# A change to a kernel

A Trainium2 kernel in raw Bass. Each change is traced through the code before it is run; then its result is given, and at the end why.

## The inputs

From the reference program:

~~~python
kernel_name = 'mk_decoder_postln_d1_seqx_r4_37e981'
~~~

The reference program's inputs, by name, type and shape:

~~~text
x: float32 [16, 128, 256]
ctx_512: float32 [16, 128, 128]
itok_BxS2xS_0_7: int32 [16, 128, 128]
L0_attn_W_q: float32 [512, 256]
L0_attn_W_k: float32 [512, 256]
L0_attn_W_v: float32 [256, 256]
L0_attn_W_alpha_w: float32 [512, 256]
L0_attn_W_alpha_b: float32 [512]
L0_attn_W_o: float32 [256, 256]
L0_xattn_proj_in: float32 [8, 512, 256]
L0_xattn_proj_out: float32 [8, 256, 512]
L0_ffn_w1_w: float32 [1024, 256]
L0_ffn_w1_s: float32 [1024]
L0_ffn_w2_w: float32 [1024, 256]
L0_ffn_w2_s: float32 [1024]
L0_ffn_h1_w: float32 [1024, 1024]
L0_ffn_h1_s: float32 [1024]
L0_ffn_h2_w: float32 [1024, 1024]
L0_ffn_h2_s: float32 [1024]
L0_ffn_w3_w: float32 [256, 1024]
L0_ffn_w3_s: float32 [256]
~~~

## The kernel

This version passes the check below. Parts that the changes do not touch are left out, as marked.

~~~python
import math
from contextlib import ExitStack
import numpy as np
import concourse.bass as bass
from concourse import mybir
F32 = mybir.dt.float32
F32R = mybir.dt.float32r
I32 = mybir.dt.int32
ALU = mybir.AluOpType
ACT = mybir.ActivationFunctionType
AX_X = mybir.AxisListType.X
RMAX = bass.bass_isa.ReduceOp.max
P = 128
B, S, D = 16, 128, 256
H, DH = 8, 64
HD = H * DH
E, DX = 8, 512
F = 1024
DC, XC, FC = D // P, DX // P, F // P
J = 4
G = B // J
N = J * S
WP = 3 * HD + D
WX = DC * DX + XC * D
WF = 2 * DC * F + 2 * FC * F + FC * D
PIECE = 512
LN_EPS = 1e-5
EPS = 1e-8
SCALE = 1.0 / math.sqrt(DH)
LOWEST = -3.0e38
IDLE = 16
WARM = 8
VANISH = EPS * 2.0 ** -26
RAISED = 2.0 ** 40
PIECES = WF // PIECE
assert S == P and B * H == P and WF % PIECE == 0 and PIECES == 2 * (2 * 8 + 6)
def decoder_kernel(nc, x, xT, wproj, wo, wv_rows, wo_rows, alpha_b, ctx, itok, wx, wffn, ffn_s, w3_s, out):
    with ExitStack() as stack:
        base = [16512]
        def region(nbytes):
            at = base[0]
            base[0] += nbytes
            return at
        def at(name, offset, shape, dt=F32):
            return nc.alloc_sbuf_tensor_at(name, [P, *shape], dt, offset=offset)
        def at_r(name, offset, shape):
            return at(name, offset, shape, F32R)
        def both(name, offset, shape):
            return at(name + "_r", offset, shape, F32R), at(name + "_f", offset, shape)
        def sem(name):
            return stack.enter_context(nc.semaphore(name))
        o_x, o_xh, o_xl = region(B * D * 4), region(B * D * 4), region(B * D * 4)
        o_w, o_ha, o_hb = region(WF * 4), region(2 * FC * N * 4), region(2 * FC * N * 4)
        x_tok = at("x_tok", o_x, [B, D])
        xT_hi = at_r("xT_hi", o_xh, [DC, B * S])
        xT_lo = at_r("xT_lo", o_xl, [DC, B * S])
        def small(name, shape, dt=F32):
            return at(name, region(-(-4 * math.prod(shape) // 32) * 32), shape, dt)
        gates, ident, scales, neq = small("gates", [B, E]), small("ident", [P]), small("scales", [4, FC]), small("neq", [PIECES])
        expert_no = small("expert_no", [E])
        bn, mv, var_eps = small("bn", [J, 6]), small("mv", [J, 2]), small("var_eps", [J])
# ... lines 62 to 113 left out
        bank = [stack.enter_context(nc.psum_tensor(f"bank{i}", [P, 512], F32)) for i in range(8)]
        v_dram = nc.dram_tensor("v_dram", (B, S, D), F32, kind="Internal").ap()
        r_dram = nc.dram_tensor("r_dram", (P, S, D), F32, kind="Internal").ap()
# ... lines 117 to 187 left out
        s_xn_ok = sem("xn_ok")
        s_xT_mm = sem("xT_mm")
        s_xThi_ok = sem("xThi_ok")
        s_xTlo_ok = sem("xTlo_ok")
        s_up_mm = sem("up_mm")
        s_relu_ok = sem("relu_ok")
        s_hlo_ok = sem("hlo_ok")
# ... lines 195 to 197 left out
        s_wxlo_ok = sem("wxlo_ok")
# ... lines 199 to 205 left out
        s_f_mv = sem("f_mv")
        s_f_ve = sem("f_ve")
        s_f_rstd = sem("f_rstd")
        s_f_xn = sem("f_xn")
        s_f_keep = sem("f_keep")
        s_f_T = sem("f_T")
        s_f_xhi = sem("f_xhi")
        s_f_xlo = sem("f_xlo")
        s_f_first = sem("f_first")
        s_f_mm = sem("f_mm")
        s_l_out = sem("l_out")
        s_f_silu = sem("f_silu")
        s_f_hf = sem("f_hf")
        s_f_hi = sem("f_hi")
        s_f_lo = sem("f_lo")
        s_e_y = sem("e_y")
        s_e_mul = sem("e_mul")
        s_e_add = sem("e_add")
        s_e_bn = sem("e_bn")
        s_e_mv = sem("e_mv")
        s_e_ve = sem("e_ve")
        s_e_rstd = sem("e_rstd")
        s_e_xo = sem("e_xo")
        wp_in = [sem(f"wp_in{n}") for n in range(4)]
        stage_in = [sem(f"stage_in{u}") for u in range(2)]
        wx_in = [[sem(f"wx_in{e}"), sem(f"wx_out{e}")] for e in range(2)]
        s_out_done = sem("out_done")
        block = stack.enter_context(nc.Block())
        def groups(eng, body, *more):
            with eng.Fori(0, G - 1) as g:
                body(g, False, *more)
            body(G - 1, True, *more)
        def groups_behind(eng, body):
            body(0, True, False)
            with eng.Fori(1, G - 1) as g:
                body(g, False, False)
            body(G - 1, False, True)
        def steps(eng, step):
            with eng.Fori(0, G - 1) as g:
                step(g, True)
            step(G - 1, False)
        def pairs_of_experts(eng, body):
            with eng.Fori(1, E // 2 - 1) as p:
                body(p, False)
            body(E // 2 - 1, True)
        IN, OUT = slice(0, DC * DX), slice(DC * DX, WX)
        COLS = {"q": (0, HD), "k": (HD, HD), "a": (2 * HD, HD), "v": (3 * HD, D)}
        UBANK = [bank[i] for i in (6, 7, 1, 2)]
        def row_products_dma(sp_, rows, done):
            with sp_.Fori(0, D) as i:
                sp_.wait_ge(s_fall_row, done + i + 1)
                sp_.dma_start(w_row[:, :], rows[bass.ds(i, 1), :].rearrange("o d -> (o d)").partition_broadcast(P)
                              ).then_inc(s_fall_rowin, 16)
        def step_path_dma(sp_):
            sp_.wait_ge(s_fall_x, 1)
            sp_.dma_start(x_tok[:, :, :], x.rearrange("b t d -> t b d")).then_inc(s_fall_x, 16)
            row_products_dma(sp_, wv_rows, 0)
            sp_.wait_ge(s_fall_step, 1)
            sp_.dma_start(v_dram.rearrange("b t d -> t b d"), v_rows[:, :, :]).then_inc(s_fall_v, 16)
            sp_.wait_ge(s_fall_v, 16)
            with sp_.Fori(0, S) as t:
                sp_.wait_ge(s_fall_step, t + 1)
                sp_.dma_start(v_now[:, :], v_dram[:, bass.ds(t, 1), :].rearrange("b o d -> b (o d)").unsqueeze(1).to_broadcast([B, H, D])
                              ).then_inc(s_fall_vin, 16)
                sp_.wait_ge(s_fall_r, t + 1)
                sp_.dma_start(r_dram[:, bass.ds(t, 1), :].rearrange("p o d -> p (o d)"), r_now[:, :]).then_inc(s_fall_rin, 16)
            sp_.wait_ge(s_fall_rin, 16 * S + 16)
            with sp_.Fori(0, B) as b:
                sp_.wait_ge(s_fall_sum, b + 1)
                sp_.dma_start(r_heads[:, :, :], r_dram[bass.ds(b * H, H)].rearrange("h t d -> t h d")).then_inc(s_fall_rin, 16)
            sp_.wait_ge(s_fall_sum, B + 1)
            row_products_dma(sp_, wo_rows, D + 1)
        def row_products(dve, dst, src, done):
            dve.sem_inc(s_fall_row, 1)
            with dve.Fori(0, D) as i:
                dve.wait_ge(s_fall_rowin, (done + i) * 16 + 16)
                for b in range(B):
                    last = dve.scalar_tensor_tensor(out=w_scratch[:, b], in0=src[:, b], scalar=1.0, in1=w_row[:, :], op0=ALU.mult, op1=ALU.mult,
                                                    accum_out=dst[:, b, bass.ds(i, 1)])
                last.then_inc(s_fall_row, 1)
            dve.wait_ge(s_fall_row, done // D * (D + 1) + D + 1)
        def step_path(dve):
            dve.wait_ge(s_u_out, B + 4)
            dve.sem_inc(s_fall_x, 1)
            dve.wait_ge(s_fall_x, 17)
            row_products(dve, v_rows, x_tok, 0)
            for b in range(B):
                dve.tensor_scalar(sgn[:, 0:D], v_rows[:, b], 0.0, 2 * EPS, ALU.is_ge, ALU.mult).then_inc(s_fall_sgn, 1)
                dve.wait_ge(s_fall_sgn, 2 * b + 1)
                dve.scalar_tensor_tensor(out=v_rows[:, b], in0=sgn[:, 0:D], scalar=EPS, in1=v_rows[:, b],
                                         op0=ALU.subtract, op1=ALU.add).then_inc(s_fall_sgn, 1)
                dve.wait_ge(s_fall_sgn, 2 * b + 2)
            dve.sem_inc(s_fall_step, 1)
            dve.sem_inc(s_fall_rin, 16)
            dve.sem_inc(s_fall_sum, 1)
            dve.memset(r_now[:, :], 0.0)
            with dve.Fori(0, S) as t:
# ... lines 303 to 334 left out
        def _(sp_):
            def load_first(e):
                for i, part in enumerate((IN, OUT)):
                    sp_.dma_start(wx_raw[:, e, part], wx[e, :, part]).then_inc(wx_in[e][i], 16)
# ... lines 339 to 354 left out
            sp_.dma_start(wo_raw[:, :, :], wo).then_inc(s_wo_in, 16)
            sp_.dma_start(x_tok[:, :, :], x.rearrange("b t d -> t b d")).then_inc(s_xtok_in, 16)
            sp_.dma_start(scales[:, :, :], ffn_s).then_inc(s_small_in, 16)
            load_first(1)
# ... lines 359 to 364 left out
            def load_expert(e, expert, units):
                sp_.wait_ge(s_up_mm, units * XC)
                sp_.dma_start(wx_raw[:, e, IN], wx[bass.ds(expert, 1), :, IN].rearrange("e p w -> p (e w)")).then_inc(wx_in[e][0], 16)
                sp_.wait_ge(s_down_mm, (units + 2) * J)
                sp_.dma_start(wx_raw[:, e, OUT], wx[bass.ds(expert, 1), :, OUT].rearrange("e p w -> p (e w)")).then_inc(wx_in[e][1], 16)
            load_expert(0, 2, 7)
            def pair(p, last):
                for u in range(8):
                    if not last or u < 6:
                        for i in range(2):
                            n = ((p - 1) * 8 + u) * 2 + i
                            sp_.wait_ge(s_stage_used, n + 1)
                            sp_.dma_start(stage[:, i], wffn[:, bass.ds(n * PIECE, PIECE)]).then_inc(stage_in[i], 16)
                    if u == 0:
                        load_expert(1, p * 2 + 1, p * 8)
                    if u == 4 and not last:
                        load_expert(0, p * 2 + 2, p * 8 + 4)
            pairs_of_experts(sp_, pair)
            sp_.wait_ge(s_up_mm, E * G * XC)
            sp_.dma_start(s3_b[:, :], w3_s.partition_broadcast(P)).then_inc(s_s3_in, 16)
            sp_.wait_ge(s_wide_f, 1)
# ... lines 386 to 390 left out
            with sp_.Fori(0, B - J) as t:
                sp_.wait_ge(s_e_xo, t + 1)
                sp_.dma_start(out[bass.ds(t, 1)].rearrange("b t d -> t (b d)"), x_tok[:, bass.ds(t, 1)].rearrange("p o d -> p (o d)")
                              ).then_inc(s_out_done, 16)
            for t in range(B - J, B):
                sp_.wait_ge(s_e_xo, t + 1)
                sp_.dma_start(out[t], x_tok[:, t]).then_inc(s_out_done, 16)
            sp_.wait_ge(s_out_done, 16 * B)
        @block.gpsimd
        def _(pool):
            pool.memset(ident[:, :], 0.0).then_inc(s_const_ok, 1)
            pool.memset(neghalf[:, :], -0.5)
            pool.memset(ones[:, :], 1.0)
            for e in range(E):
                pool.memset(expert_no[:, e:e + 1], float(e))
            pool.wait_ge(s_const_ok, 1)
            pool.affine_select(out=ident[:, :], in_=ident[:, :], compare_op=ALU.not_equal, fill=1.0, base=0,
                               pattern=[[-1, P]], channel_multiplier=1).then_inc(s_const_ok, 1)
            pool.wait_ge(s_const_ok, 2)
            def low_half(t):
                pool.wait_ge(s_xs_hi_ok, t + 1)
                tile = lambda x_: x_[:, bass.ds(t, 1)].rearrange("p o c s -> p (o c) s")
                pool.tensor_tensor(tile(xs_lo), tile(x0T), tile(xs_hi).bitcast(F32), ALU.subtract).then_inc(s_xs_lo_ok, 1)
            def low_v(n, g, c):
                pool.wait_ge(s_vhi_ok, n + 1)
                cols = bass.ds(g * N, N)
                pool.tensor_tensor(vT_lo[:, c, cols], vp[:, c], vT_hi[:, c, cols].bitcast(F32), ALU.subtract).then_inc(s_vlo_ok, 1)
            for j in range(J):
                low_half(j)
# ... lines 420 to 442 left out
            def expert_low(e, n):
                for c in range(4):
                    pool.wait_ge(s_wxhi_ok, n * 4 + c + 1)
                    a = slice(c * WX // 4, (c + 1) * WX // 4)
                    pool.tensor_tensor(wx_lo[:, e, a], wx_raw[:, e, a], wx_hi[:, e, a].bitcast(F32), ALU.subtract).then_inc(s_wxlo_ok, 1)
            def root(g):
                pool.wait_ge(s_ve_ok, g)
                pool.tensor_tensor(rstd[:, :], var_eps[:, :], neghalf[:, :], ALU.pow).then_inc(s_rstd_ok, 1)
# ... lines 451 to 456 left out
            def step(g, front):
                if front:
                    root(g + 1)
            steps(pool, step)
            expert_low(0, 2)
            def pair(p, last):
                expert_low(1, p * 2 + 1)
                if not last:
                    expert_low(0, p * 2 + 2)
            pairs_of_experts(pool, pair)
            def ln_rstd(sem_in, sem_out, n, a=slice(0, J)):
                pool.wait_ge(sem_in, n)
                pool.tensor_tensor(rstd[:, a], var_eps[:, a], neghalf[:, a], ALU.pow).then_inc(sem_out, 1)
# ... lines 470 to 474 left out
            def ffn(g, last, exact):
                if not last:
                    ln_rstd(s_f_ve, s_f_rstd, g + 2)
                for part in range(3 if last else 1):
                    ln_rstd(s_e_ve, s_e_rstd, g + 1 + part, (slice(0, 2), slice(2, 3), slice(3, 4))[part] if last else slice(0, J))
# ... lines 480 to 482 left out
            with pool.Else():
                groups(pool, ffn, False)
                pool.nop()
        @block.scalar
        def _(act):
# ... lines 488 to 495 left out
            def high_half(t):
                tile = lambda x_: x_[:, bass.ds(t, 1)].rearrange("p o c s -> p (o c) s")
                act.activation(tile(xs_hi), tile(x0T), ACT.Copy).then_inc(s_xs_hi_ok, 1)
            def high_v(n, g, c):
                act.wait_ge(s_v_out, n + 3)
                act.activation(vT_hi[:, c, bass.ds(g * N, N)], vp[:, c], ACT.Copy).then_inc(s_vhi_ok, 1)
                act.wait_ge(s_vsize_ok, n + 2)
                act.activation(v_size[:, :], vp[:, c], ACT.Abs, accum_out=v_sizes[:, bass.ds(n, 1)]).then_inc(s_vsize_ok, 1)
# ... lines 504 to 516 left out
            def absolute(t, r):
                act.wait_ge(s_al_out, t + 3)
                act.wait_ge(s_sp_ok, t + 1)
                act.activation(sp[:, r], al[:, r], ACT.Abs).then_inc(s_abs_ok, 1)
            def exponential(t, r):
                act.wait_ge(s_abs_ok, t + 1)
                act.activation(sp[:, r], sp[:, r], ACT.Exp, scale=-1.0).then_inc(s_exp_ok, 1)
            def logarithm(t, r):
                act.wait_ge(s_exp_ok, t + 1)
                act.activation(sp[:, r], sp[:, r], ACT.Ln, bias=1.0).then_inc(s_ln_ok, 1)
# ... lines 527 to 537 left out
                    act.wait_ge(s_q_mm, t + 1)
                    act.wait_ge(s_qk_ok, t + 1)
                    act.activation(q_sb[:, r], bank[r * 3 + 1][:, :], ACT.Copy).then_inc(s_q_out, 1)
                    if j < J - 1 or not last:
                        logarithm(t, r)
                    if j == J - 2 and last:
                        exponential(t + 1, 1 - r)
                        logarithm(t + 1, 1 - r)
                    if j < J - 1 or not last:
                        act.wait_ge(s_k_mm, t + 1)
                        act.activation(k_sb[:, r], bank[r * 3 + 2][:, :], ACT.Copy).then_inc(s_k_out, 1)
                    if first:
                        act.wait_ge(s_x0T_in, 32)
                        high_half(t + J)
                    at = j - (2 if first else 1)
                    if last:
                        for c in range(DC if j == 1 else 0):
                            high_v(g * DC + c, g, c)
                    elif 0 <= at < DC:
                        high_v(g * DC + at, g, at)
                    elif not first and not last:
                        for part in wx_in[0]:
                            act.wait_ge(part, 16)
                        a = bass.ds(((g - 1) * 2 + j // 3) * (WX // 4), WX // 4)
                        act.activation(wx_hi[:, 0, a], wx_raw[:, 0, a], ACT.Copy).then_inc(s_wxhi_ok, 1)
                    if j == 0 and last:
                        act.wait_ge(s_wo_in, 16)
                        act.activation(wo_hi[:, :, :], wo_raw[:, :, :], ACT.Copy).then_inc(s_wo_hi_ok, 1)
            groups_behind(act, project)
            def expert_high(e, n, parts=range(4)):
                for c in parts:
                    if c % 2 == 0:
                        act.wait_ge(wx_in[e][c // 2], (n - e) * 8 + 16)
                    a = slice(c * WX // 4, (c + 1) * WX // 4)
                    act.activation(wx_hi[:, e, a], wx_raw[:, e, a], ACT.Copy).then_inc(s_wxhi_ok, 1)
            for t in range(2 * J):
                act.wait_ge(s_u_mm, t + 1)
                act.activation(u_sb[:, t], UBANK[t % 4][:, 0:D], ACT.Copy).then_inc(s_u_out, 1)
            act.wait_ge(s_tab_d, 2)
            act.activation(decT[:, :], decT[:, :], ACT.Exp).then_inc(s_tab_exp, 1)
            act.activation(betT[:, :], betT[:, :], ACT.Exp).then_inc(s_tab_exp, 1)
            for t in range(2 * J, B):
                act.wait_ge(s_u_mm, t + 1)
                act.activation(u_sb[:, t], UBANK[t % 4][:, 0:D], ACT.Copy).then_inc(s_u_out, 1)
            expert_high(1, 1)
            def halves_x(g):
                for j in range(J):
                    act.wait_ge(s_xT_mm, g * J + j + 1)
                    act.activation(xT_hi[:, :, bass.ds((g * J + j) * S, S)], bank[4 + j][:, 0:D].rearrange("p (c s) -> p c s", c=DC),
                                   ACT.Copy).then_inc(s_xThi_ok, 1)
            def relu(unit, place, c, b):
                act.wait_ge(s_up_mm, unit * XC + c + 1)
                act.wait_ge(s_down_mm, (unit + 1) * J)
                act.activation(hx_hi[:, place, c], bank[b][:, :], ACT.Relu).then_inc(s_relu_ok, 1)
            def step(g, front):
                for c in range(XC):
                    relu(g * 2 + 1, 1, c, c % 2)
                    if c == 1:
                        if front:
                            halves_x(g + 1)
                        else:
                            expert_high(0, 2, (0, 1))
                for c in range(XC):
                    relu(g * 2 + 2, 0, c, c % 2)
                    if c == 1 and not front:
                        expert_high(0, 2, (2, 3))
            halves_x(0)
            for c in range(XC):
                relu(0, 0, c, 4 + c)
            steps(act, step)
            def keep(n0):
                for j in range(J):
                    act.wait_ge(s_f_xn, n0 + j + 1)
                    act.activation(x_tok[:, bass.ds(n0 + j, 1)].rearrange("p o d -> p (o d)"), xn2[:, j], ACT.Copy).then_inc(s_f_keep, 1)
            def norm2_T(n0, exact, done=s_f_xhi):
                for j in range(J):
                    act.wait_ge(s_f_T, n0 + j + 1)
                    src = bank[4 + j][:, 0:D].rearrange("p (c s) -> p c s", c=DC)
                    dst = (xf_hi if exact else xf_wide)[:, :, j * S:j * S + S]
                    act.activation(dst, src, ACT.Copy).then_inc(done, 1)
            def pair(p, last):
                for u in range(8):
                    if u < 7 or not last:
                        for c in range(XC):
                            relu(p * 8 + u + 1, (u + 1) % 2, c, c % 2)
                    if u == 1:
                        expert_high(1, p * 2 + 1)
                    if u == 5 and not last:
                        expert_high(0, p * 2 + 2)
                    if u == 7 and last:
                        keep(0)
                        norm2_T(0, True)
            pairs_of_experts(act, pair)
            act.wait_ge(s_wide_f, 1)
            wide = act.value_load(wide_flag[0:1, 0:1], min_val=0, max_val=1)
            def high(count, m):
                act.wait_ge(s_f_hf, count + 1 + 4)
                act.activation(ha_hi[:, m], hf[:, m % 3], ACT.Copy).then_inc(s_f_hi, 1)
# ... lines 636 to 662 left out
            with act.Else():
                act.wait_ge(s_f_xlo, J)
                norm2_T(0, False, s_f_first)
                groups(act, ffn, False)
                act.nop()
        @block.tensor
        def _(pe):
            def product(dst, pairs, inc=None):
                for n, (a, b) in enumerate(pairs):
                    mm = pe.matmul(dst, a, b, start=(n == 0), stop=(n == len(pairs) - 1))
                if inc is not None:
                    mm.then_inc(inc, 1)
                return mm
            def three(a_hi, a_lo, b_hi, b_lo):
                return [(a_hi, b_hi), (a_hi, b_lo), (a_lo, b_hi)]
            def values(g):
                pe.wait_ge(s_wp_lo_ok, 4 * DC)
                pe.wait_ge(s_xs_lo_ok, g * J + J)
                for o in range(DC):
                    pe.wait_ge(s_v_out, g * DC + o + 1)
                    a = slice(3 * HD + o * P, 3 * HD + o * P + P)
                    rows = slice(g * J, g * J + J)
                    product(bank[6 + o][:, :].rearrange("p (j s) -> p j s", j=J), [pair for c in range(DC) for pair in three(
                        wp_hi[:, c, a], wp_lo[:, c, a], xs_hi[:, rows, c], xs_lo[:, rows, c])], s_v_mm)
            def project(t, n):
                r = t % 2
                c0, cn = COLS["aqk"[n]]
                pe.wait_ge(s_xs_lo_ok, t + 1)
                pe.wait_ge((s_al_out, s_q_out, s_k_out)[n], t + 1)
                for c in range(DC):
                    for i, (x_, w_) in enumerate(((xs_hi, wp_hi), (xs_lo, wp_hi), (xs_hi, wp_lo))):
                        if t == 0:
                            pe.wait_ge(s_wp_lo_ok if i == 2 else s_wp_hi_ok, n * DC + c + 1)
                        mm = pe.matmul(bank[r * 3 + n][:, :], x_[:, t, c], w_[:, c, c0:c0 + cn],
                                       start=(c == 0 and i == 0), stop=(c == DC - 1 and i == 2))
                mm.then_inc((s_a_mm, s_q_mm, s_k_mm)[n], 1)
            pe.wait_ge(s_const_ok, 2)
            for _ in range(WARM):
                pe.matmul(bank[7][:, 0:P], ident[:, :], ident[:, :], start=True, stop=True)
            for n in range(3):
                project(0, n)
                project(1, n)
            for t in range(1, B - 2):
                for n in range(3 if t > 1 else 0):
                    project(t, n)
                if t % J == (0 if t >= J else 1):
                    values(t // J)
            for t, n in ((B - 2, 0), (B - 1, 0), (B - 2, 1), (B - 2, 2), (B - 1, 1), (B - 1, 2)):
                project(t, n)
            def output(t):
                pe.wait_ge(s_u_out, t + 1)
                pe.wait_ge(s_vlo_ok, t // J * DC + DC + 2)
                a = slice(t * S, t * S + S)
                product(UBANK[t % 4][:, 0:D], [pair for c in range(DC) for pair in three(
                    vT_hi[:, c, a], vT_lo[:, c, a], wo_hi[:, c], wo_lo[:, c])], s_u_mm)
            pe.wait_ge(s_v_out, G * DC + 2)
            pe.wait_ge(s_wo_lo_ok, 1)
            for t in range(2 * J):
                if t == 2:
                    pe.wait_ge(s_q_out, B + 1)
                if t == 3:
                    pe.wait_ge(s_k_out, B + 1)
                output(t)
            pe.wait_ge(s_sp_ok, B + 2)
            pe.transpose(bank[0][:, 0:P], a_tok[:, :, :].rearrange("p b h -> p (b h)"), ident[:, :]).then_inc(s_ba_T, 1)
            pe.wait_ge(s_b_red, B + 2)
            pe.transpose(bank[3][:, 0:P], b_tok[:, :, :].rearrange("p b h -> p (b h)"), ident[:, :]).then_inc(s_ba_T, 1)
            for t in range(2 * J, 3 * J + 1):
                output(t)
            pe.wait_ge(s_chain, 8)
            pe.transpose(bank[0][:, P:2 * P], BT[:, :], ident[:, :]).then_inc(s_B_T, 1)
            output(3 * J + 1)
            pe.wait_ge(s_extremes_ok, 1)
            pe.matmul(bank[3][0:1, P:P + 3], ones[:, :], extremes[:, :], start=True, stop=True).then_inc(s_extremes_T, 1)
            for t in range(3 * J + 2, 4 * J):
                output(t)
            pe.wait_ge(s_c_ok, 1)
            for _ in range(IDLE):
                pe.matmul(bank[0][:, 0:P], ident[:, :], ident[:, :], start=True, stop=True)
            pe.wait_ge(s_u_out, B + 4)
            def turned(g):
                for j in range(J):
                    pe.wait_ge(s_xn_ok, g * J + j + 1)
                    pe.transpose(bank[4 + j][:, 0:P], x_tok[:, g * J + j, 0:P], ident[:, :])
                    pe.transpose(bank[4 + j][:, P:2 * P], x_tok[:, g * J + j, P:2 * P], ident[:, :]).then_inc(s_xT_mm, 1)
            def up(unit, e, g, c, expert, b):
                if c == 0:
                    pe.wait_ge(s_xTlo_ok, g * J + J)
                    pe.wait_ge(s_wxlo_ok, expert * 4 + 2)
                wi_hi = wx_hi[:, e, IN].rearrange("p (c d) -> p c d", c=DC)
                wi_lo = wx_lo[:, e, IN].rearrange("p (c d) -> p c d", c=DC)
                if b < 2 and (unit, c) not in ((1, 0), (1, 1)) if isinstance(unit, int) else b < 2:
                    pe.wait_ge(s_hlo_ok, unit * XC + c + 1)
                a, cols = slice(c * P, c * P + P), (slice(g * N, g * N + N) if isinstance(g, int) else bass.ds(g * N, N))
                product(bank[b][:, :], [pair for i in range(DC) for pair in three(
                    wi_hi[:, i, a], wi_lo[:, i, a], xT_hi[:, i, cols], xT_lo[:, i, cols])], s_up_mm)
            def down(unit, place, e, j, expert):
                wo_h = wx_hi[:, e, OUT].rearrange("p (c d) -> p c d", c=XC)
                wo_l = wx_lo[:, e, OUT].rearrange("p (c d) -> p c d", c=XC)
                if j == 0:
                    pe.wait_ge(s_wxlo_ok, expert * 4 + 4)
                pe.wait_ge(s_gated_ok, unit * J + j + 1)
                a = slice(j * S, j * S + S)
                for c in range(XC):
                    if j == 0:
                        pe.wait_ge(s_hlo_ok, unit * XC + c + 1 + 2)
                    for i, (x_, w_) in enumerate(three(hx_hi[:, place, c, a], hx_lo[:, place, c, a], wo_h[:, c], wo_l[:, c])):
                        mm = pe.matmul(bank[2 + j % 2][:, 0:D], x_, w_, start=(c == 0 and i == 0), stop=(c == XC - 1 and i == 2))
                mm.then_inc(s_down_mm, 1)
            pe.sem_inc(s_down_mm, 2 * J)
            turned(0)
            for c in range(XC):
                up(0, 0, 0, c, 0, 4 + c)
            for n in range(2 * G):
                for c in range(XC):
                    if n % 2 == 0 and n < 2 * G - 2 and c == 2:
                        turned(n // 2 + 1)
                    e, g = ((n + 1) % 2, (n + 1) // 2) if n < 2 * G - 1 else (0, 0)
                    up(n + 1, e, g, c, e if n < 2 * G - 1 else 2, c % 2)
                    down(n, n % 2, n % 2, c, n % 2)
            def norm2_T(n0):
                for j in range(J):
                    pe.wait_ge(s_f_xn, n0 + j + 1)
                    pe.transpose(bank[4 + j][:, 0:P], xn2[:, j, 0:P], ident[:, :])
                    pe.transpose(bank[4 + j][:, P:2 * P], xn2[:, j, P:2 * P], ident[:, :]).then_inc(s_f_T, 1)
            def pair(p, last):
                for u in range(8):
                    for c in range(XC):
                        if u == 7 and last and c == 2:
                            norm2_T(0)
                        if u < 7:
                            up(p * 8 + u + 1, (u + 1) // G, (u + 1) % G, c, p * 2 + (u + 1) // G, c % 2)
                        elif not last:
                            up(p * 8 + 8, 0, 0, c, p * 2 + 2, c % 2)
                        down(p * 8 + u, u % 2, u // G, c, p * 2 + u // G)
            pairs_of_experts(pe, pair)
            pe.wait_ge(s_wide_f, 1)
            wide = pe.value_load(wide_flag[0:1, 0:1], min_val=0, max_val=1)
            W1, W2, H1, H2, W3 = 0, DC * F, 2 * DC * F, 2 * DC * F + FC * F, 2 * DC * F + 2 * FC * F
            def ffn(g, last, exact):
                wf = wf_hi if exact else wf_raw
                x_parts = [xf_hi, xf_lo] if exact else [xf_wide]
                a_parts = [ha_hi, ha_lo] if exact else [ha_wide]
                b_parts = [hb_hi, hb_lo] if exact else [hb_wide]
                pe.wait_ge(s_f_xlo if exact else s_f_xhi, g * J + J)
                for m in range(FC):
# ... lines 809 to 813 left out
                    for o, b in ((W1, r), (W2, r + 1)):
                        pe.wait_ge(s_f_hf, g * FC + m + 1)
                        mm = product(bank[b][:, :], [(wf[:, o + c * F + m * P:o + c * F + m * P + P], part[:, c])
                                                     for c in range(DC) for part in x_parts])
                    mm.then_inc(s_f_mm, 1)
                for layer, (o, parts) in enumerate(((H1, a_parts), (H2, b_parts))):
                    for m in range(FC):
# ... lines 821 to 825 left out
                        for k in range(FC):
# ... lines 827 to 833 left out
                            for i, part in enumerate(parts):
                                mm = pe.matmul(bank[m % 4][:, :], wf[:, o + k * F + m * P:o + k * F + m * P + P], part[:, k],
                                               start=(k == 0 and i == 0), stop=(k == FC - 1 and i == len(parts) - 1))
                        mm.then_inc(s_f_mm, 1)
                    if layer == 0 and not last:
                        norm2_T((g + 1) * J)
                if not last:
                    pe.wait_ge(s_f_xlo if exact else s_f_xhi, (g + 2) * J)
                for pair in ((0, 1), (2,), (3,)) if last else ((0, 1), (2, 3)):
                    for k in range(FC):
                        if pair[0] == 0:
                            pe.wait_ge(s_f_lo, g * 3 * FC + 2 * FC + k + 4) if exact else pe.wait_ge(s_l_out, g * 2 * FC + FC + k + 1)
                        for j in pair:
                            a = slice(j * S, j * S + S)
                            for i, part in enumerate(a_parts):
                                mm = pe.matmul(bank[4 + j][:, 0:D], part[:, k, a], wf[:, W3 + k * D:W3 + k * D + D],
                                               start=(k == 0 and i == 0), stop=(k == FC - 1 and i == len(a_parts) - 1))
                            if k == FC - 1:
                                mm.then_inc(s_e_y, 1)
            with pe.If(wide < 1):
                groups(pe, ffn, True)
                pe.nop()
            with pe.Else():
                pe.wait_ge(s_raw_in, 16)
                pe.wait_ge(s_f_first, J)
                groups(pe, ffn, False)
                pe.nop()
        @block.vector
        def _(dve):
# ... lines 863 to 867 left out
            def low_weights(n):
                c0, cn = COLS["aqkv"[n]]
                for c in range(DC):
                    dve.wait_ge(s_wp_hi_ok, n * DC + c + 1)
                    dve.tensor_tensor(wp_lo[:, c, c0:c0 + cn], wp_raw[:, c, c0:c0 + cn], wp_hi[:, c, c0:c0 + cn].bitcast(F32),
                                      ALU.subtract).then_inc(s_wp_lo_ok, 1)
# ... lines 874 to 877 left out
            def gate(b, e, scratch):
                dve.scalar_tensor_tensor(
                    out=scratch, in0=itok_sb[:, bass.ds(b, 1)].rearrange("p b k -> p (b k)"), scalar=expert_no[:, bass.ds(e, 1)],
                    in1=ctx_sb[:, bass.ds(b, 1)].rearrange("p b k -> p (b k)"), op0=ALU.is_equal, op1=ALU.mult,
                    accum_out=gates[:, bass.ds(b, 1), bass.ds(e, 1)].rearrange("p b e -> p (b e)"))
            def a_sum(t, r):
                dve.wait_ge(s_ln_ok, t + 1)
                dve.scalar_tensor_tensor(out=sp[:, r], in0=al[:, r], scalar=0.0, in1=sp[:, r], op0=ALU.max,
                                         op1=ALU.add).then_inc(s_sp_sum, 1)
                dve.wait_ge(s_sp_sum, t + 1)
                dve.tensor_reduce(a_tok[:, bass.ds(t, 1)].rearrange("p o h -> p (o h)"), sp[:, r].rearrange("p (h d) -> p h d", h=H),
                                  AX_X, ALU.add).then_inc(s_sp_ok, 1)
            def b_sum(t, r):
                dve.wait_ge(s_qk_ok, t + 3)
                dve.tensor_reduce(b_tok[:, bass.ds(t, 1)].rearrange("p o h -> p (o h)"), qk[:, r].rearrange("p (h d) -> p h d", h=H),
                                  AX_X, ALU.add).then_inc(s_b_red, 1)
            def take_v(n, c):
                dve.wait_ge(s_v_mm, n + 1)
                dve.wait_ge(s_v_out, n + 2)
                dve.tensor_scalar(sgn[:, :], bank[6 + c][:, :], 0.0, 2 * EPS, ALU.is_ge, ALU.mult).then_inc(s_sgn_ok, 1)
                dve.wait_ge(s_sgn_ok, n + 1)
                dve.wait_ge(s_vlo_ok, n + 1)
                dve.wait_ge(s_vsize_ok, n + 1)
                dve.scalar_tensor_tensor(out=vp[:, c], in0=sgn[:, :], scalar=EPS, in1=bank[6 + c][:, :],
                                         op0=ALU.subtract, op1=ALU.add).then_inc(s_v_out, 1)
# ... lines 903 to 940 left out
            def group_row(g, j):
                return x_tok[:, bass.ds(g * J + j, 1)].rearrange("p o d -> p (o d)")
            def norm_means(n0, stats, means, var):
                for j in range(J):
                    dve.wait_ge(stats, n0 + j + 1)
                    dve.sem_inc(s_bn_tick, 1)
                    dve.bn_aggr(mv[:, j], bn[:, j]).then_inc(means, 1)
                dve.wait_ge(means, n0 + J)
                dve.tensor_scalar(var_eps[:, :], mv[:, :, 1], LN_EPS, None, ALU.add).then_inc(var, 1)
            def residual(g, j, added, stats):
                row_sum(g, j, added)
                row_stats(g, j, added, stats)
            def row_sum(g, j, added):
                t = g * J + j
                dve.wait_ge(s_u_out, t + 1 + 4)
                dve.scalar_tensor_tensor(out=group_row(g, j), in0=u_sb[:, bass.ds(t, 1)].rearrange("p o d -> p (o d)"),
                                         scalar=c_tok[:, bass.ds(t, 1)], in1=group_row(g, j), op0=ALU.mult, op1=ALU.add).then_inc(added, 1)
            def row_stats(g, j, added, stats):
                t = g * J + j
                dve.wait_ge(added, t + 1)
                dve.sem_inc(s_bn_tick, 1)
                dve.bn_stats(bn[:, j], group_row(g, j)).then_inc(stats, 1)
            chain = [0]
            def link(instruction):
                instruction.then_inc(s_chain, 1)
                chain[0] += 1
                dve.wait_ge(s_chain, chain[0])
# ... lines 968 to 973 left out
            dve.tensor_tensor(betT[:, :], bT[:, :], mT[:, :], ALU.subtract).then_inc(s_tab_d, 1)
            link(dve.tensor_tensor(decT[:, 1:S], aT[:, 1:S], mT[:, 0:S - 1], ALU.add))
            dve.memset(decT[:, 0:1], 0.0)
            dve.tensor_tensor(decT[:, 1:S], decT[:, 1:S], mT[:, 1:S], ALU.subtract).then_inc(s_tab_d, 1)
            dve.wait_ge(s_tab_exp, 2)
            link(dve.memset(decT[:, 0:1], 0.0))
            link(dve.tensor_tensor_scan(eT[:, :], decT[:, :], betT[:, :], 0.0, ALU.mult, ALU.add))
            link(dve.reciprocal(rT[:, :], eT[:, :]))
            link(dve.tensor_tensor(BT[:, :], betT[:, :], rT[:, :], ALU.mult))
            dve.memset(AT[:, 0:1], 0.0)
            link(dve.tensor_tensor(AT[:, 1:S], decT[:, 1:S], eT[:, 0:S - 1], ALU.mult))
            dve.tensor_tensor(AT[:, :], AT[:, :], rT[:, :], ALU.mult).then_inc(s_A_ok, 1)
            link(dve.tensor_reduce(lowest[:, 0:1], BT[:, :], AX_X, ALU.min))
            dve.reciprocal(extremes[:, 2:3], lowest[:, 0:1])
            dve.wait_ge(s_A_ok, 1)
            link(dve.tensor_reduce(lowest[:, 1:2], AT[:, :], AX_X, ALU.max))
            dve.tensor_scalar(extremes[:, 0:1], lowest[:, 1:2], RAISED, None, ALU.mult)
            dve.tensor_reduce(extremes[:, 1:2], v_sizes[:, :], AX_X, ALU.max).then_inc(s_extremes_ok, 1)
            dve.wait_ge(s_B_T, 1)
            dve.tensor_reduce(c_tok[:, :], bank[0][:, P:2 * P].rearrange("p (b h) -> p b h", h=H), AX_X, ALU.add).then_inc(s_c_ok, 1)
            dve.wait_ge(s_c_ok, 1)
            dve.wait_ge(s_xtok_in, 16)
            row_sum(0, 0, s_res_ok)
            for j in range(J):
                if j < J - 1:
                    row_sum(0, j + 1, s_res_ok)
                row_stats(0, j, s_res_ok, s_bn_ok)
            norm_means(0, s_bn_ok, s_mv_ok, s_ve_first)
            dve.wait_ge(s_extremes_T, 1)
            link(dve.tensor_scalar(products[0:1, :], bank[3][0:1, P:P + 1], bank[3][0:1, P + 1:P + 2], None, ALU.mult))
            dve.tensor_scalar(flag[0:1, :], products[0:1, :], bank[3][0:1, P + 2:P + 3], RAISED * VANISH, ALU.mult, ALU.is_le).then_inc(s_flag_ok, 1)
            dve.wait_ge(s_flag_ok, 1)
            plain = dve.value_load(flag[0:1, 0:1], min_val=0, max_val=1)
            def rest():
                dve.sem_inc(s_hlo_ok, 2)
                dve.sem_inc(s_gated_ok, 2)
                dve.sem_inc(s_stage_used, 2)
                dve.sem_inc(s_f_hf, 4)
                dve.sem_inc(s_f_lo, 3)
                dve.sem_inc(s_e_mul, 1)
                def norm_apply(row, dst, g, root, normed):
                    dve.wait_ge(root, g + 1)
                    for j in range(J):
                        dve.tensor_scalar(dst(j), row(j), mv[:, j, 0:1], rstd[:, j:j + 1], ALU.subtract, ALU.mult).then_inc(normed, 1)
                def halves_x(g):
                    for j in range(J):
                        dve.wait_ge(s_xThi_ok, g * J + j + 1)
                        cols = bass.ds((g * J + j) * S, S)
                        dve.tensor_tensor(xT_lo[:, :, cols], bank[4 + j][:, 0:D].rearrange("p (c s) -> p c s", c=DC),
                                          xT_hi[:, :, cols].bitcast(F32), ALU.subtract).then_inc(s_xTlo_ok, 1)
                def low(unit, place, c, b):
                    dve.wait_ge(s_relu_ok, unit * XC + c + 1)
                    dve.scalar_tensor_tensor(out=hx_lo[:, place, c], in0=bank[b][:, :], scalar=0.0, in1=hx_hi[:, place, c].bitcast(F32),
                                             op0=ALU.max, op1=ALU.subtract).then_inc(s_hlo_ok, 1)
                def gated(unit, g, j, expert):
                    dve.wait_ge(s_down_mm, unit * J + j + 1 + 2 * J)
                    dve.wait_ge(s_gated_ok, unit * J + j + 1)
                    gate = gates[:, bass.ds(g * J + j, 1), bass.ds(expert, 1)].rearrange("p b e -> p (b e)")
                    dve.scalar_tensor_tensor(out=group_row(g, j), in0=bank[2 + j % 2][:, 0:D], scalar=gate, in1=group_row(g, j),
                                             op0=ALU.mult, op1=ALU.add).then_inc(s_gated_ok, 1)
                def rows_added(g, c):
                    residual(g, c, s_res_ok, s_bn_ok)
                    if c == XC - 1:
                        norm_means(g * J, s_bn_ok, s_mv_ok, s_ve_ok)
                def step(g, front, further):
                    for c in range(XC):
                        low(g * 2 + 1, 1, c, c % 2)
                        if c == 0 and front:
                            norm_apply(lambda j: group_row(g + 1, j), lambda j: group_row(g + 1, j), g + 1, s_rstd_ok, s_xn_ok)
                        if c == 2 and front:
                            halves_x(g + 1)
                        gated(g * 2, g, c, 0)
                        for e in range(2, 4):
                            gate(g * J + c, e, masked_late[:, c * 2 + e - 2])
                    for c in range(XC):
                        low(g * 2 + 2, 0, c, c % 2)
                        if further:
                            rows_added(g + 2, c)
                        gated(g * 2 + 1, g, c, 1)
                        if front:
                            for e in range(2):
                                gate((g + 1) * J + c, e, masked_late[:, c * 2 + e])
                norm_apply(lambda j: group_row(0, j), lambda j: group_row(0, j), 0, s_rstd_ok, s_xn_ok)
                dve.sem_inc(s_again, 1)
                halves_x(0)
                dve.wait_ge(s_again_ok, 1)
                for c in range(XC):
                    low(0, 0, c, 4 + c)
                    if c < 2:
                        rows_added(1, c)
                rows_added(1, 2)
                rows_added(1, 3)
                with dve.Fori(0, G - 2) as g:
                    step(g, True, True)
                step(G - 2, True, False)
                step(G - 1, False, False)
                def take_piece(p, u, i):
                    n = ((p - 1) * 8 + u) * 2 + i
                    dve.wait_ge(stage_in[i], (n - i) * 8 + 16)
                    dve.tensor_copy(wf_hi[:, bass.ds(n * PIECE, PIECE)], stage[:, i]).then_inc(s_st_cmp, 1)
                    dve.wait_ge(s_st_cmp, n + 1)
                    dve.scalar_tensor_tensor(out=stage[:, i], in0=stage[:, i], scalar=1.0, in1=wf_hi[:, bass.ds(n * PIECE, PIECE)].bitcast(F32),
                                             op0=ALU.mult, op1=ALU.not_equal, accum_out=neq[:, bass.ds(n, 1)]).then_inc(s_stage_used, 1)
                def norm2_stats(n0):
                    for j in range(J):
                        dve.bn_stats(bn[:, j], x_tok[:, bass.ds(n0 + j, 1)].rearrange("p o d -> p (o d)")).then_inc(s_f_bn, 1)
                    norm_means(n0, s_f_bn, s_f_mv, s_f_ve)
                def norm2_apply(n0, g):
                    norm_apply(lambda j: x_tok[:, bass.ds(n0 + j, 1)].rearrange("p o d -> p (o d)"), lambda j: xn2[:, j], g, s_f_rstd, s_f_xn)
                def norm2_low(n0):
                    for j in range(J):
                        dve.wait_ge(s_f_xhi, n0 + j + 1)
                        src = bank[4 + j][:, 0:D].rearrange("p (c s) -> p c s", c=DC)
                        cols = slice(j * S, j * S + S)
                        dve.tensor_tensor(xf_lo[:, :, cols], src, xf_hi[:, :, cols].bitcast(F32), ALU.subtract).then_inc(s_f_xlo, 1)
                def pair(p, last):
                    for u in range(8):
                        for c in range(XC):
# ... lines 1092 to 1104 left out
                        if u == 6 and last:
                            norm2_apply(0, 0)
                            dve.wait_ge(s_wide_a, 1)
                            dve.tensor_scalar(wide_flag[:, :], wide_all[:, :], 0.0, None, ALU.is_gt).then_inc(s_wide_f, 1)
                pairs_of_experts(dve, pair)
                dve.wait_ge(s_gated_ok, B * E + 2)
                dve.wait_ge(s_wide_f, 1)
# ... lines 1112 to 1114 left out
                def low_part(g, n):
                    layer, m = divmod(n, FC)
                    dve.wait_ge(s_f_hi, g * 3 * FC + n + 1)
                    dst, hi = [(ha_lo, ha_hi), (hb_lo, hb_hi), (ha_lo, ha_hi)][layer]
                    dve.tensor_tensor(dst[:, m], hf[:, n % 3], hi[:, m].bitcast(F32), ALU.subtract).then_inc(s_f_lo, 1)
                def ffn(g, last, exact):
# ... lines 1121 to 1143 left out
                    def summed(j):
                        t = g * J + j
                        dve.wait_ge(s_e_y, t + 1)
                        dve.tensor_tensor(y_s[:, j % 2], bank[4 + j][:, 0:D], s3_b[:, :], ALU.mult).then_inc(s_e_mul, 1)
                        dve.wait_ge(s_e_mul, t + 2)
                        row = x_tok[:, bass.ds(t, 1)].rearrange("p o d -> p (o d)")
                        dve.tensor_tensor(row, y_s[:, j % 2], row, ALU.add).then_inc(s_e_add, 1)
                        dve.wait_ge(s_e_add, t + 1)
                        dve.sem_inc(s_bn_tick, 1)
                        dve.bn_stats(bn[:, j], row).then_inc(s_e_bn, 1)
                    def means(part):
                        for j in part:
                            dve.wait_ge(s_e_bn, g * J + j + 1)
                            dve.sem_inc(s_bn_tick, 1)
                            dve.bn_aggr(mv[:, j], bn[:, j]).then_inc(s_e_mv, 1)
                        dve.wait_ge(s_e_mv, g * J + part[-1] + 1)
                        a = slice(part[0], part[-1] + 1)
                        dve.tensor_scalar(var_eps[:, a], mv[:, a, 1], LN_EPS, None, ALU.add).then_inc(s_e_ve, 1)
                    def scaled(part, n):
                        dve.wait_ge(s_e_rstd, n)
                        for j in part:
                            dve.tensor_scalar(group_row(g, j), group_row(g, j), mv[:, j, 0:1], rstd[:, j:j + 1], ALU.subtract, ALU.mult).then_inc(s_e_xo, 1)
# ... lines 1166 to 1184 left out
                with dve.Else():
                    groups(dve, ffn, False)
                    dve.nop()
            with dve.If(plain > 0):
# ... lines 1189 to 1201 left out
def tiled(w, chunks):
    return np.ascontiguousarray(np.asarray(w).T.reshape(chunks, P, -1).transpose(1, 0, 2))
def laid_out(i):
    a = {k: np.asarray(v) for k, v in i.items()}
    words = lambda *ws: np.ascontiguousarray(np.concatenate([w.reshape(P, -1) for w in ws], axis=1))
    return {
        "x": np.ascontiguousarray(a["x"]),
        "xT": np.ascontiguousarray(a["x"].reshape(B, S, DC, P).transpose(3, 0, 2, 1)),
# ... lines 1210 to 1222 left out
def kernel(**inputs):
    import concourse.bacc as bacc
    from concourse.bass_utils import run_bass_kernel_spmd
    nc = bacc.Bacc("TRN2", target_bir_lowering=False, num_devices=1)
    arrays, args = {}, []
    for name, array in laid_out(inputs).items():
        arrays[f"in_{name}"] = array
        args.append(nc.dram_tensor(f"in_{name}", array.shape, mybir.dt.from_np(array.dtype), kind="ExternalInput").ap())
    args.append(nc.dram_tensor("out_0", (B, S, D), F32, kind="ExternalOutput").ap())
    decoder_kernel(nc, *args)
    return run_bass_kernel_spmd(nc, [arrays], core_ids=[0]).results[0]["out_0"]
~~~

## The check

Each version is built for the chip and then run in the instruction-level simulator with its race detector on. The run must end, and the outputs must be finite and agree with the reference within bounds. A version can fail by a data race, a semaphore race, a deadlock, NaN or inf, wrong values, a read of memory that it has not written, or a refusal by the build. The simulator fills memory that was never written with NaN and refuses most reads of bytes that still belong to an earlier tile.

## Change 1, to the kernel above

~~~diff
--- before.py
+++ after.py
@@ -251,6 +251,8 @@
         IN, OUT = slice(0, DC * DX), slice(DC * DX, WX)
         COLS = {"q": (0, HD), "k": (HD, HD), "a": (2 * HD, HD), "v": (3 * HD, D)}
         UBANK = [bank[i] for i in (6, 7, 1, 2)]
+        def x_bank(g, j):
+            return bank[j if isinstance(g, int) and g == 0 else 4 + j][:, 0:D]
         def row_products_dma(sp_, rows, done):
             with sp_.Fori(0, D) as i:
                 sp_.wait_ge(s_fall_row, done + i + 1)
@@ -583,7 +585,7 @@
             def halves_x(g):
                 for j in range(J):
                     act.wait_ge(s_xT_mm, g * J + j + 1)
-                    act.activation(xT_hi[:, :, bass.ds((g * J + j) * S, S)], bank[4 + j][:, 0:D].rearrange("p (c s) -> p c s", c=DC),
+                    act.activation(xT_hi[:, :, bass.ds((g * J + j) * S, S)], x_bank(g, j).rearrange("p (c s) -> p c s", c=DC),
                                    ACT.Copy).then_inc(s_xThi_ok, 1)
             def relu(unit, place, c, b):
                 act.wait_ge(s_up_mm, unit * XC + c + 1)
@@ -717,7 +719,7 @@
                     vT_hi[:, c, a], vT_lo[:, c, a], wo_hi[:, c], wo_lo[:, c])], s_u_mm)
             pe.wait_ge(s_v_out, G * DC + 2)
             pe.wait_ge(s_wo_lo_ok, 1)
-            for t in range(2 * J):
+            for t in range(2 * J - 1):
                 if t == 2:
                     pe.wait_ge(s_q_out, B + 1)
                 if t == 3:
@@ -727,7 +729,7 @@
             pe.transpose(bank[0][:, 0:P], a_tok[:, :, :].rearrange("p b h -> p (b h)"), ident[:, :]).then_inc(s_ba_T, 1)
             pe.wait_ge(s_b_red, B + 2)
             pe.transpose(bank[3][:, 0:P], b_tok[:, :, :].rearrange("p b h -> p (b h)"), ident[:, :]).then_inc(s_ba_T, 1)
-            for t in range(2 * J, 3 * J + 1):
+            for t in range(2 * J - 1, 3 * J + 1):
                 output(t)
             pe.wait_ge(s_chain, 8)
             pe.transpose(bank[0][:, P:2 * P], BT[:, :], ident[:, :]).then_inc(s_B_T, 1)
@@ -743,19 +745,25 @@
             def turned(g):
                 for j in range(J):
                     pe.wait_ge(s_xn_ok, g * J + j + 1)
-                    pe.transpose(bank[4 + j][:, 0:P], x_tok[:, g * J + j, 0:P], ident[:, :])
-                    pe.transpose(bank[4 + j][:, P:2 * P], x_tok[:, g * J + j, P:2 * P], ident[:, :]).then_inc(s_xT_mm, 1)
+                    pe.transpose(x_bank(g, j)[:, 0:P], x_tok[:, g * J + j, 0:P], ident[:, :])
+                    pe.transpose(x_bank(g, j)[:, P:2 * P], x_tok[:, g * J + j, P:2 * P], ident[:, :]).then_inc(s_xT_mm, 1)
             def up(unit, e, g, c, expert, b):
                 if c == 0:
-                    pe.wait_ge(s_xTlo_ok, g * J + J)
+                    pe.wait_ge(s_xThi_ok, g * J + J)
                     pe.wait_ge(s_wxlo_ok, expert * 4 + 2)
                 wi_hi = wx_hi[:, e, IN].rearrange("p (c d) -> p c d", c=DC)
                 wi_lo = wx_lo[:, e, IN].rearrange("p (c d) -> p c d", c=DC)
                 if b < 2 and (unit, c) not in ((1, 0), (1, 1)) if isinstance(unit, int) else b < 2:
                     pe.wait_ge(s_hlo_ok, unit * XC + c + 1)
                 a, cols = slice(c * P, c * P + P), (slice(g * N, g * N + N) if isinstance(g, int) else bass.ds(g * N, N))
-                product(bank[b][:, :], [pair for i in range(DC) for pair in three(
-                    wi_hi[:, i, a], wi_lo[:, i, a], xT_hi[:, i, cols], xT_lo[:, i, cols])], s_up_mm)
+                for i in range(DC):
+                    pe.matmul(bank[b][:, :], wi_hi[:, i, a], xT_hi[:, i, cols], start=(i == 0), stop=False)
+                    pe.matmul(bank[b][:, :], wi_lo[:, i, a], xT_hi[:, i, cols], start=False, stop=False)
+                if c == 0:
+                    pe.wait_ge(s_xTlo_ok, g * J + J)
+                for i in range(DC):
+                    mm = pe.matmul(bank[b][:, :], wi_hi[:, i, a], xT_lo[:, i, cols], start=False, stop=(i == DC - 1))
+                mm.then_inc(s_up_mm, 1)
             def down(unit, place, e, j, expert):
                 wo_h = wx_hi[:, e, OUT].rearrange("p (c d) -> p c d", c=XC)
                 wo_l = wx_lo[:, e, OUT].rearrange("p (c d) -> p c d", c=XC)
@@ -1019,7 +1027,7 @@
                     for j in range(J):
                         dve.wait_ge(s_xThi_ok, g * J + j + 1)
                         cols = bass.ds((g * J + j) * S, S)
-                        dve.tensor_tensor(xT_lo[:, :, cols], bank[4 + j][:, 0:D].rearrange("p (c s) -> p c s", c=DC),
+                        dve.tensor_tensor(xT_lo[:, :, cols], x_bank(g, j).rearrange("p (c s) -> p c s", c=DC),
                                           xT_hi[:, :, cols].bitcast(F32), ALU.subtract).then_inc(s_xTlo_ok, 1)
                 def low(unit, place, c, b):
                     dve.wait_ge(s_relu_ok, unit * XC + c + 1)
~~~

### Trace

1. The diff, hunk by hunk.
 - New `x_bank(g, j)`: columns 0:256 of bank j when g is the Python int 0, of bank 4+j otherwise.
 - Scalar `halves_x` reads through `x_bank`.
 - The first `output` loop ends at t=6 rather than 7. The loop after the two a/b transposes starts at 7. This touches banks 0, 3 and 2 (`UBANK[3]`), plus `s_u_mm`, `s_u_out`, `s_ba_T`.
 - `turned` writes through `x_bank`.
 - `up` waits for `s_xThi_ok` first, issues the four products with `xT_hi`, waits for `s_xTlo_ok` when c==0, then issues the two with `xT_lo`.
 - Vector `halves_x` reads through `x_bank`.

2. Do the three engines choose the same bank? Group 0 is `turned(0)`, scalar `halves_x(0)` and vector `halves_x(0)`, all with the int 0: banks 0 to 3. Later groups: PE calls `turned(n // 2 + 1)` with n=0,2,4, so ints 1, 2, 3 and banks 4 to 7. Scalar calls `halves_x(g + 1)` only with front true, inside Fori, where g is a runtime value: banks 4 to 7. Vector calls it inside Fori and once from `step(G - 2, True, False)` with int 3: bank 4+j. All agree. Slices 0:P and P:2P of a 256-column view stay in one bank.

3. Moved `output(7)`: can this form a cycle? PE runs outputs 0 to 6, then waits for `s_sp_ok` >= 18 and `s_b_red` >= 18. Those come from `a_sum` and `b_sum`, fed by scalar work in the project phase, which precedes scalar's u_sb loop. That phase needs no `s_u_mm` in the printed lines (part of it is left out). Scalar copies t=0..6, then waits for `s_u_mm` >= 8. PE issues both transposes and `output(7)`, which waits for `s_u_out` >= 8. With an initial 4, implied by the final wait B+4, that is copy t=3, available. Scalar then waits for `s_tab_d` >= 2, which needs the transposes, already issued. `output(8)` needs 9, copy t=4. `output(12)` needs 13, copy t=8, which follows the two Exp activations; their inputs depend on `s_ba_T` and nothing later from PE. No cycle.

4. The waits t==2 and t==3 remain inside the shorter range, so banks 1 and 2 keep their guards. `output(7)` waits for `s_vlo_ok` >= 1*2+2+2 = 6 as before. Outputs use banks 6, 7, 1, 2 and the a/b transposes banks 0 and 3, so swapping them shares no bank. All 16 outputs are still issued once: 0-6, 7-12, 13, 14-15.

5. Who last used banks 0 to 3 before `turned(0)`?
 - Bank 0: the `c_tok` reduce reads P:2P and increments `s_c_ok`; PE waits for that before the IDLE matmuls, which are PE's own writes.
 - Banks 1 and 2: last scalar reads are copies of outputs 14 and 15; `pe.wait_ge(s_u_out, B + 4)` is 20 = 4+16, all copies done.
 - Bank 3: `products` and `flag` on vector read row 0, columns P:P+3. Does anything keep PE's transpose j=3 off those reads? `turned(0)` waits for `s_xn_ok` >= 1..4, incremented only by `norm_apply` in `rest`. Vector passes `dve.wait_ge(s_flag_ok, 1)` and a linked wait on `products` before it. The reads are complete before the first increment.
 - Columns 0:P of banks 0 and 3, the turned tables, feed `decT` and `betT`, ahead of BT and `c_tok`. The exact readers are in lines left out, but all results are consumed long before `s_xn_ok`.

6. Early writes of banks 4 to 7 by `up(0, 0, 0, c, 0, 4 + c)`. These now start at `s_xThi_ok` >= 4, while vector may still be reading group 0's transposes. Those sit in banks 0 to 3, so the Trainium skill's PSUM page, where two engines on one bank and quadrant at once raise an error, is not touched. Other readers of 4 to 7: scalar's q copy of tile 15 used bank 4, and vector's product with `q_sb` read tile 15's k in bank 5. The PE count `B + 1` on `s_q_out` does not cover tile 15 by itself, since B+2 would be its final value. Does something else? The scalar u_sb copies come after the q copy on scalar, whose queue is strict FIFO, and `s_u_out` >= 20 was waited for; vector's read of bank 5 comes ahead of its last `s_b_red` increment, and PE waited for `s_b_red` >= B+2. `s_xThi_ok` comes from still later scalar instructions. Banks 6 and 7 are covered by the same 20.

7. Unit 1 reuses banks 0 and 1 without a `s_hlo_ok` wait: the exemption covers (1,0) and (1,1). Those banks now hold group 0's transposes. Could PE overwrite bank 0 before vector has read it? `up(1, ..., c=0)` waits only for `s_xThi_ok` >= 4 ahead of its first matmul. However, `up(0, ..., c=0)` earlier on the same queue executed `pe.wait_ge(s_xTlo_ok, g * J + J)`, value 4, before its last two matmuls. Every later PE instruction is after all four vector reads. For c=2, bank 0 needs `s_hlo_ok` >= 7, 2 plus lows 0 to 4, so unit 1's c=0 has been read.

8. `down(0, ..)` writes banks 2 and 3, after the same `s_xTlo_ok` >= 4, so transposes j=2, 3 have been read. `turned(1)` writes banks 4 to 7, where up(0) results lived. It needs `s_xn_ok` >= 5, which vector gives after `low(0, 0, c, 4 + c)` for all c, and each low waits for its relu. Closed.

9. Split sums in `up`. c==0, middle case unit 2, g=1: waits are `s_xThi_ok` >= 8, `s_wxlo_ok` >= 6 and `s_hlo_ok` >= 9. The last means lows 0 to 6, thus bank 0's use by unit 1 c=2 has been read by both scalar and vector. Writing bank 0 before `s_xTlo_ok` >= 8 meets no other user: vector is then reading 4+j. The products are hi·hi, lo·hi per i, then hi·lo per i: the same six terms. `start` is true only at i=0's first matmul and `stop` only on the final one. Nothing else enters that bank between, and the first matmul resets the bits over the same columns.

10. Operands of the split: `wx_lo` is read after the `s_wxlo_ok` wait; `xT_lo` only after `s_xTlo_ok` at c==0, with c=1..3 behind it in order. For g=3, both need 16, reached by the last halves. In pairs g is `(u + 1) % G`, at most 3, so waits stay at 16 or less and hold already. `s_up_mm` is incremented once per call, on the last matmul, so every DMA, relu and weight reload threshold keeps its meaning.

11. Deadlock from the new wait placement: `s_xThi_ok` depends on `turned`, issued earlier on PE (n even, c==2, ahead of unit n+2's c==0). Vector's `halves_x(g + 1)` at c==2 comes after `low(g*2+1, .., 2)`, which needs `up(n+1, c=2)`, issued right after `turned` and not dependent on the new group's halves. Progress holds as in the old order.

12. Weighing. No fault found. The riskiest new access is vector's read of banks 0 and 1 against unit 1's unguarded writes. The `s_xTlo_ok` >= 4 wait within `up(0, ..., c=0)` closes it. The bank 3 transpose is next, closed by `s_flag_ok` ahead of `s_xn_ok`. Residual doubt lies in lines left out that may touch banks 0 and 3. The forecast is that this version passes.

Verdict before the run: it passes the check (chance of passing: 90 in 100).

### Result

The version passed the check. It also gave the right result on a Trainium2 chip.

## Why change 1 passed

A near version failed with a data race:

~~~text
PsumBankConflict: PSUM bank conflict (core 0): PE WRITE(bank4) and the earlier DVE READ(bank4) both use PSUM bank 4, partitions 0-31, and nothing orders them: the earlier instruction is DVE instruction #139 and engine PE is only synchronized with DVE instructions through #138.
Prior Instruction I-7388 : DVE TensorTensor wait:S[xThi_ok]>=1 out=[dt.float32r@xT_lo_51_set:[[4096, 128], [2048, 2], [1, 128]]] in=[dt.float32@bank4_set:[[512, 128], [1, 256]], dt.float32@xT_hi_50_set:[[4096, 128], [2048, 2], [1, 128]]] op=AluOpType.subtract  update:S[xTlo_ok]++1
[cut]
~~~

From that version to this one:

~~~diff
--- before.py
+++ after.py
@@ -252,4 +252,6 @@
         COLS = {"q": (0, HD), "k": (HD, HD), "a": (2 * HD, HD), "v": (3 * HD, D)}
         UBANK = [bank[i] for i in (6, 7, 1, 2)]
+        def x_bank(g, j):
+            return bank[j if isinstance(g, int) and g == 0 else 4 + j][:, 0:D]
         def row_products_dma(sp_, rows, done):
             with sp_.Fori(0, D) as i:
@@ -584,5 +586,5 @@
                 for j in range(J):
                     act.wait_ge(s_xT_mm, g * J + j + 1)
-                    act.activation(xT_hi[:, :, bass.ds((g * J + j) * S, S)], bank[4 + j][:, 0:D].rearrange("p (c s) -> p c s", c=DC),
+                    act.activation(xT_hi[:, :, bass.ds((g * J + j) * S, S)], x_bank(g, j).rearrange("p (c s) -> p c s", c=DC),
                                    ACT.Copy).then_inc(s_xThi_ok, 1)
             def relu(unit, place, c, b):
@@ -744,6 +746,6 @@
                 for j in range(J):
                     pe.wait_ge(s_xn_ok, g * J + j + 1)
-                    pe.transpose(bank[4 + j][:, 0:P], x_tok[:, g * J + j, 0:P], ident[:, :])
-                    pe.transpose(bank[4 + j][:, P:2 * P], x_tok[:, g * J + j, P:2 * P], ident[:, :]).then_inc(s_xT_mm, 1)
+                    pe.transpose(x_bank(g, j)[:, 0:P], x_tok[:, g * J + j, 0:P], ident[:, :])
+                    pe.transpose(x_bank(g, j)[:, P:2 * P], x_tok[:, g * J + j, P:2 * P], ident[:, :]).then_inc(s_xT_mm, 1)
             def up(unit, e, g, c, expert, b):
                 if c == 0:
@@ -1026,5 +1028,5 @@
                         dve.wait_ge(s_xThi_ok, g * J + j + 1)
                         cols = bass.ds((g * J + j) * S, S)
-                        dve.tensor_tensor(xT_lo[:, :, cols], bank[4 + j][:, 0:D].rearrange("p (c s) -> p c s", c=DC),
+                        dve.tensor_tensor(xT_lo[:, :, cols], x_bank(g, j).rearrange("p (c s) -> p c s", c=DC),
                                           xT_hi[:, :, cols].bitcast(F32), ALU.subtract).then_inc(s_xTlo_ok, 1)
                 def low(unit, place, c, b):
~~~

It could most easily break where `up` now starts its `xT_hi` products after `pe.wait_ge(s_xThi_ok, g * J + J)` and ahead of the `s_xTlo_ok` wait. Vector may then still be reading the turned x out of PSUM for `xT_lo`. For unit 0, `up(0, 0, 0, c, 0, 4 + c)` writes bank 4 first.

In the near version group 0's turned x also lay in `bank[4 + j]`. The message names a PE write of bank 4 against the DVE subtract that waits for `xThi_ok` >= 1 and bumps `xTlo_ok`. That is the j=0 read of `halves_x(0)`; the PE instruction is unnamed, likely the first matmul of `up(0, ...)`.

`x_bank` puts group 0 in banks 0 to 3 on PE, Scalar and Vector alike, so that write meets no reader. Their next writers, unit 1 in banks 0 and 1 and `down` in banks 2 and 3, follow on PE the wait `pe.wait_ge(s_xTlo_ok, g * J + J)` inside unit 0's c == 0, value 4, so all four reads are done. Before `turned(0)`, `s_u_out` >= 20 and Vector's `s_flag_ok` wait ahead of `s_xn_ok` clear banks 1, 2 and 3.

The deciding rule is in the message, and the PSUM page agrees: two engines on one bank and quadrant need an order.

The trace in hindsight. The forecast was right. Steps 6 and 7 decided it: unit 0's early writes miss banks 0 to 3, and the `s_xTlo_ok` >= 4 wait covers their reuse by unit 1.

Step 9 is false in one number: "`s_wxlo_ok` >= 6". For unit 2, n is 1, so e is (1+1)%2 = 0, expert is 0, and the wait is 0*4+2 = 2. The conclusion stands, since the weights of expert 0 are the ones read. Step 7 says that `up(1, ..., c=0)` "waits only for `s_xThi_ok` >= 4" ahead of its first matmul. It also waits there for `s_wxlo_ok` >= 1*4+2 = 6, which does not count vector's reads, so the argument of step 7 is unchanged.

Step 5 left the readers of the turned a and b tables to unprinted lines, and step 3 rested partly on unprinted project lines. The pass settles both for the simulator, and the correct chip result agrees.

To carry over. When a matmul is released before another engine has finished reading turned data from PSUM, check that its output bank differs from every bank still being read, and that the reused banks' next writers follow a wait counting all those reads.
